# A change to a kernel

A Trainium2 kernel in raw Bass. Each change is traced through the code before it is run; then its result is given, and at the end why.

## The inputs

The reference program's inputs, by name, type and shape:

~~~text
x: float32 [8, 256, 256]
ctx_1024: float32 [8, 256, 256]
g_xattn: float32 [1]
g_ffn: float32 [1]
L0_xattn_Wq: float32 [256, 256]
L0_xattn_Wk: float32 [256, 256]
L0_xattn_Wv: float32 [256, 256]
L0_ffn_Wg: float32 [8, 256]
L0_ffn_W1: float32 [8, 512, 256]
L0_ffn_b1: float32 [8, 512]
L0_ffn_A1: float32 [8, 16, 256]
L0_ffn_B1: float32 [8, 512, 16]
L0_ffn_W2: float32 [8, 256, 512]
L0_ffn_b2: float32 [8, 256]
L0_ffn_A2: float32 [8, 16, 512]
L0_ffn_B2: float32 [8, 256, 16]
L0_ffn_W3: float32 [8, 512, 256]
L0_ffn_b3: float32 [8, 512]
L0_ffn_A3: float32 [8, 16, 256]
L0_ffn_B3: float32 [8, 512, 16]
~~~

## The kernel

This version passes the check below. Parts that the changes do not touch are left out, as marked.

~~~python
from contextlib import ExitStack
import numpy as np
import concourse.bass as bass
from concourse import mybir
F32 = mybir.dt.float32
F32R = mybir.dt.float32r
BF16 = mybir.dt.bfloat16
I32 = mybir.dt.int32
U32 = mybir.dt.uint32
ALU = mybir.AluOpType
ACT = mybir.ActivationFunctionType
AX = mybir.AxisListType.X
P = 128
B, S, D = 8, 256, 256
E, HID, R, K = 8, 512, 16, 2
TOK = B * S
NJ = TOK // P
CH = D // P
HC = HID // P
TPB = S // P
NT_SLOTS = TOK * K // P + E - 1
XBUF = 4
XRING = 3
KJ = K * NJ
JA = NJ - 2 * TPB
JB = NJ - JA
SPARE = JB + 1
NV = JA * K + E * SPARE
NA = NV - E * SPARE - E
KA, KB, KQ = K * JA, K * JB, 8
BRING = 4
BSLOT = (0, 1, 2, 0, 1, 3, 2, 0, 1, 3, 2, 0, 1, 3, 2, 0)
TURN = E // 2
FIXED = 6
SAFE = -(-(JA * P - (E - 1) * (P - 1)) // P)
EPS = 1e-5
GAMMA = 0.96875
KINDS = 3
WCOL = CH * HID
UNITS = 2 * KINDS
UC = WCOL // 2
LCOL = D + HID
LROWS = 3 * R
KEPT = 5
NSTAGE = 8
LAST_TWO = E * UNITS - 2
BCOL = 2 * HID + D
C_TRI, C_IOTA, C_SEG = 0, P, 2 * P
C_HI = 3 * P
C_TILE = C_HI + KJ
C_E = C_TILE + NT_SLOTS
C_P = C_E + E
C_PAD = C_P + 1
C_END = C_PAD + 1
def flamingo(nc, x, ctxT, wqkv, tables, mask, gates_in, w_all, lora, biases, wgT, ident_in, consts, out):
    xn2_d = nc.dram_tensor("xn2_rows", (TOK, D + K), F32, kind="Internal").ap()
    out_rows = out.rearrange("b s d -> (b s) d")
    lora_d = nc.dram_tensor("lora_parts", (E - KEPT, LROWS, KINDS * LCOL), F32, kind="Internal").ap()
    lora_rows = lora_d.rearrange("e (r a) c -> (e r) a c", a=3)
    whole = ExitStack()
    with whole:
        def sb(stack, name, shape, dt=F32):
            return stack.enter_context(nc.sbuf_tensor(name, shape, dt))
        def sem(name):
            return whole.enter_context(nc.semaphore(name))
        bank = [whole.enter_context(nc.psum_tensor(f"bank{i}", [P, 512], F32)) for i in range(8)]
        WH = sb(whole, "WH", [P, E * KINDS * WCOL], F32R)
        WL = sb(whole, "WL", [P, E * KINDS * WCOL], BF16)
# ... lines 69 to 109 left out
        LS = [sb(folds, f"LS{i}", [P, LCOL], F32R) for i in range(2)]
# ... lines 111 to 117 left out
        OHB = sb(late, "OHB", [P, K, E, JB], BF16); HB = sb(late, "HB", [P, E, NJ], BF16); HSB = sb(late, "HSB", [P, E, NJ], BF16)
        ZB = sb(late, "ZB", [P, E, JB]); PKB = sb(late, "PKB", [P, K, E, JB]); posB = sb(late, "posB", [P, K, JB])
        posiB = sb(late, "posiB", [P, KB], I32); sliB = sb(late, "sliB", [P, KB], I32); vliB = sb(late, "vliB", [P, KB], I32)
        slB = sb(late, "slB", [P, KB]); vlB = sb(late, "vlB", [P, KB])
        BSB = sb(late, "BSB", [P, KB, P], BF16)
        INB = sb(late, "INB", [P, KB, NV], BF16); ATB = sb(late, "ATB", [P, KB, NV], BF16); PPB = sb(late, "PPB", [P, KB, NV], BF16)
# ... lines 124 to 130 left out
        ETB = sb(late, "ETB", [1, NT_SLOTS - NA, E]); PVB = sb(late, "PVB", [1, NT_SLOTS - NA, E])
# ... lines 132 to 147 left out
        INA = sb(slots, "INA", [P, KA, NV], BF16); ATA = sb(slots, "ATA", [P, KA, NV], BF16); PPA = sb(slots, "PPA", [P, KA, NV], BF16)
        BSA = sb(slots, "BSA", [P, KA // KQ, P, KQ], BF16)
        slots.close()
        xh = [sb(tiles, f"xh{p}", [P, D], F32R) for p in range(2)]
        xl = [sb(tiles, f"xl{p}", [P, D], F32R) for p in range(2)]
        xb = [sb(tiles, f"xb{p}", [P, D], BF16) for p in range(2)]
        h1 = sb(tiles, "h1", [P, HID])
        g = sb(tiles, "g", [P, HID])
        gh = sb(tiles, "gh", [P, HID], F32R); gl = sb(tiles, "gl", [P, HID], F32R)
        gb = sb(tiles, "gb", [P, HID], BF16)
        ys = [sb(tiles, f"ys{p}", [P, D]) for p in range(2)]
        first = ExitStack()
        gidxA = sb(first, "gidxA", [P, NV], I32); sidxA = sb(first, "sidxA", [P, NV], U32)
        is1A = sb(first, "is1A", [P, NV]); is0A = sb(first, "is0A", [P, NV])
        valA = sb(first, "valA", [P, NV])
        BB = [sb(first, f"BB{r}", [P, BCOL]) for r in range(BRING)]
        first.close()
        BA = sb(tiles, "BA", [P, E, BCOL])
        tiles.close()
        gidxB, sidxB = cst[:, C_TRI:C_TRI + NV].bitcast(I32), cst[:, C_TRI + NV:C_TRI + 2 * NV].bitcast(U32)
        is1B, is0B = cst[:, C_SEG:C_SEG + NV], cst[:, C_SEG + NV:C_SEG + 2 * NV]
        s_waited = sem("s_waited")
        s_kw, s_ktab, s_vtab, s_tab, s_gin, s_cst = sem("s_kw"), sem("s_ktab"), sem("s_vtab"), sem("s_tab"), sem("s_gin"), sem("s_cst")
        s_xload, s_ctx = [sem(f"s_xload{r}") for r in range(XRING)], [sem(f"s_ctx{p}") for p in range(2)]
        s_stage = [sem(f"s_stage{i}") for i in range(NSTAGE)]
        s_lraw, s_lhi, s_lround = sem("s_lraw"), sem("s_lhi"), sem("s_lround")
        s_lstore = sem("s_lstore")
        s_lrest = [sem(f"s_lrest{i}") for i in (1, 2)]
        s_ls = [sem(f"s_ls{i}") for i in range(KINDS)]
        s_store, s_last = sem("s_store"), sem("s_last")
        s_eps, s_tg = sem("s_eps"), sem("s_tg")
        s_idle, s_lzero = sem("s_idle"), sem("s_lzero")
        s_unit, s_add, s_wh, s_wl = sem("s_unit"), sem("s_add"), sem("s_wh"), sem("s_wl")
        s_kproj, s_vproj, s_qproj = sem("s_kproj"), sem("s_vproj"), sem("s_qproj")
        s_krot, s_qrot, s_kT, s_qT, s_v = sem("s_krot"), sem("s_qrot"), sem("s_kT"), sem("s_qT"), sem("s_v")
        s_scores, s_ret, s_out, s_x2 = sem("s_scores"), sem("s_ret"), sem("s_out"), sem("s_x2")
        s_mv1, s_sd1, s_nm1, s_xn, s_xnTp, s_xnT = sem("s_mv1"), sem("s_sd1"), sem("s_nm1"), sem("s_xn"), sem("s_xnTp"), sem("s_xnT")
        s_mv2, s_sd2, s_nm2, s_xn2, s_xn2Tp, s_xn2T = (sem("s_mv2"), sem("s_sd2"), sem("s_nm2"), sem("s_xn2"), sem("s_xn2Tp"),
                                                 sem("s_xn2T"))
        s_logit, s_L = sem("s_logit"), sem("s_L")
        s_ln = sem("s_ln")
        s_top, s_two = sem("s_top"), sem("s_two")
        s_r = sem("s_r")
        s_bb, s_ba = [sem(f"s_bb{r}") for r in range(BRING)], [sem(f"s_ba{x}") for x in range(E)]
        s_h1b, s_h3b, s_b2g = sem("s_h1b"), sem("s_h3b"), sem("s_b2g")
        s_fixed, s_grid = sem("s_fixed"), sem("s_grid")
        s_oh, s_H, s_rank, s_slots = sem("s_oh"), sem("s_H"), sem("s_rank"), sem("s_slots")
        s_ind, s_bs, s_hi, s_pp = sem("s_ind"), sem("s_bs"), sem("s_hi"), sem("s_pp")
        s_rows, s_routed, s_eid, s_col = sem("s_rows"), sem("s_routed"), sem("s_eid"), sem("s_col")
        s_e2, s_dl, s_w = sem("s_e2"), sem("s_dl"), sem("s_w")
        s_gates, s_gates_d, s_g0, s_gs = sem("s_gates"), sem("s_gates_d"), sem("s_g0"), sem("s_gs")
        s_xg = [sem(f"s_xg{q}") for q in range(XBUF)]
        s_xT, s_xh, s_xl, s_xb = sem("s_xT"), sem("s_xh"), sem("s_xl"), sem("s_xb")
        s_h1, s_h3, s_silu, s_g = sem("s_h1"), sem("s_h3"), sem("s_silu"), sem("s_g")
        s_gT, s_gh, s_gl, s_gb = sem("s_gT"), sem("s_gh"), sem("s_gl"), sem("s_gb")
        s_y, s_ys = sem("s_y"), sem("s_ys")
        s_scat = [sem(f"s_scat{p}") for p in range(2)]
        block = whole.enter_context(nc.Block())
        pK, pQ, pV, pT, pS, pO = bank[:6]
        pW = bank[6:8]
        pL = pQ[:, 0:TPB * E]
        def batch_steps(step):
            for s in range(B):
                step(s, s % 2, s >= 1, s >= 2)
        def tile_steps(engine, step):
            for i in range(NT_SLOTS):
                step(i, i % XBUF, i == 0, i + 1 < NT_SLOTS)
        def half(s, u):
            return (s - u) // 2
        def pos_wait(eng, sm, val):
            if not isinstance(val, int) or val > 0:
                eng.wait_ge(sm, val)
        def stage_of(n):
            return n % NSTAGE if n < LAST_TWO else n - LAST_TWO
        def stage_loads(n):
            return n // NSTAGE + (1 if n < LAST_TWO else 2)
        def stage_last(n):
            return n - NSTAGE if n < LAST_TWO else n - UNITS
        def ls_of(s, kind):
            if s == E - 1 and kind == KINDS - 1:
                return 0, s * KINDS + 1
            return kind, (s - 1) * KINDS + kind + 1
        def bias_loads(i):
            return 16 * BSLOT[:i + 1].count(BSLOT[i])
        def settle(eng):
            eng.sem_inc(s_waited, 1)
        idle_x = tA[:].rearrange("p m t -> p (m t)").bitcast(BF16)
        lspace = lambda e: WH[:, e * KINDS * WCOL:e * KINDS * WCOL + KINDS * LCOL]
        lraw = lspace(KEPT - 1).bitcast(F32)
        lpart = [lspace(KEPT + i) for i in range(3)]
        lA = [(k * LCOL, k * LCOL + (D if k < 2 else HID)) for k in range(KINDS)]
        lB = [(lA[k][1], (k + 1) * LCOL) for k in range(KINDS)]
        spare_w = WH[:, (E - 1) * KINDS * WCOL:E * KINDS * WCOL]
        class carve:
            at = 0
        def spare(n, dt):
            words = -(-n * (2 if dt == BF16 else 4) // 32) * 8
            part = spare_w[:, carve.at:carve.at + words].bitcast(dt)
            carve.at += words
            return part[:, 0:n]
        trimA, onesA = spare(P, BF16), spare(P, BF16)
        OHA = spare(K * E * JA, BF16).rearrange("p (k e j) -> p k e j", k=K, e=E)
        HA, HSA = spare(E * NJ, BF16), spare(E * NJ, BF16)
        HA3 = HA.rearrange("p (e j) -> p e j", e=E)
        ZA = spare(E * JA, F32).rearrange("p (e j) -> p e j", e=E)
        PKA = spare(K * E * JA, F32).rearrange("p (k e j) -> p k e j", k=K, e=E)
        posA = spare(KA, F32).rearrange("p (k j) -> p k j", k=K)
        posiA, sliA, vliA = spare(KA, I32), spare(KA, I32), spare(KA, I32)
        slA, vlA = spare(KA, BF16), spare(KA, BF16)
        tiA, tsA, F9 = spare(E, I32), spare(E, I32), spare(E + 1, F32)
        c5 = spare(E, F32)
        cFA = spare(E, F32)
        ETA = spare(NA * E, F32).rearrange("p (i e) -> p i e", e=E)
        efA = spare(NA, F32)
        dlA, e2A, denA, waA, wbA = (spare(JA, F32) for _ in range(5))
        viA, gofA, nhA = spare(NV, I32), spare(NV, F32), spare(NV, F32)
        kj1 = spare(KJ, BF16)
        junk, junk2 = spare(1, F32), spare(1, F32)
        kjA = spare(KA * NV, BF16).rearrange("p (w v) -> p w v", v=NV)
        slots_x = last_low.rearrange("p (s w) -> p s w", w=KQ)
        w_dst = lambda t, e, m: t[:, bass.ds((e * UNITS + m) * UC, UC)]
        @block.sync
        def _(sp):
            def load_x(t):
                sp.dma_start(xs[t][:], x[t]).then_inc(s_xload[t], 16)
            def load_ctx(t, u):
                sp.dma_start(cx[u][:], ctxT[t]).then_inc(s_ctx[u], 16)
            def load_factors(s, u, kind):
                lb, before = ls_of(s, kind)
                pos_wait(sp, s_unit, 2 * before)
                cols = slice(kind * LCOL, (kind + 1) * LCOL)
                if s == 0:
                    sp.wait_ge(s_lzero, kind + 1)
                if s >= KEPT:
                    if s == KEPT and kind == 0:
                        sp.wait_ge(s_lstore, 3 * 16)
                    sp.dma_start(LS[lb][0:LROWS, :].bitcast(F32), lora_d[s - KEPT, :, cols]).then_inc(s_ls[lb], 3 * 16)
                    return
                for part in range(3):
                    if s == 0 and kind == 0:
                        if part == 0:
                            sp.wait_ge(s_lhi, 1)
                        else:
                            sp.wait_ge(s_lround, part)
                            sp.wait_ge(s_lrest[part - 1], KINDS)
                    sp.dma_start(LS[lb][part * R:(part + 1) * R, :].bitcast(F32), lpart[part][s * R:(s + 1) * R, cols].bitcast(F32)
                                 ).then_inc(s_ls[lb], 16)
            def load_weights(s, u, kind):
                for m in (2 * kind, 2 * kind + 1):
                    n = s * UNITS + m
                    pos_wait(sp, s_wl, stage_last(n) + 1)
                    b = stage_of(n)
                    sp.dma_start(stage[b][:, :], w_all[s, m]).then_inc(s_stage[b], 16)
            def load_units(s, u, kind):
                load_factors(s, u, kind)
                if s > 0:
                    load_weights(s, u, kind)
            load_x(0)
            sp.dma_start(cx[0][:], ctxT[0]).then_inc(s_ctx[0], 16)
            sp.dma_start(wq[:, 1], wqkv[:, 1]).then_inc(s_kw, 16)
            sp.dma_start(tab_k, tables[:, 2:4]).then_inc(s_ktab, 16)
            sp.dma_start(ident[:], ident_in).then_inc(s_vtab, 16)
            sp.dma_start(wq[:, 2], wqkv[:, 2]).then_inc(s_vtab, 16)
            sp.dma_start(lraw, lora).then_inc(s_lraw, 16)
            sp.dma_start(wq[:, 0], wqkv[:, 0]).then_inc(s_tab, 16)
            sp.dma_start(tab_q[:], tables[:, 0:2]).then_inc(s_tab, 16)
            sp.dma_start(msk, mask).then_inc(s_tab, 16)
            sp.dma_start(wg[:], wgT).then_inc(s_tab, 16)
            load_x(1)
            load_ctx(1, 1)
            sp.dma_start(cst[:], consts).then_inc(s_cst, 16)
            for kind in range(KINDS):
                load_weights(0, 0, kind)
            for s in range(E - 1):
                for kind in range(KINDS):
                    load_units(s, s % 2, kind)
            def load_biases(i):
                r = BSLOT[i]
                if i == 0:
                    sp.wait_ge(s_eid, 1)
                e = sp.value_load(eid[0:1, i:i + 1], min_val=0, max_val=E - 1)
                if i == 0:
                    sp.wait_ge(s_scores, B)
                elif i == 1:
                    sp.wait_ge(s_out, B)
                    sp.wait_ge(s_xg[0], 16)
                elif i == 2:
                    sp.wait_ge(s_xg[2], 16)
                    sp.wait_ge(s_x2, B)
                    sp.wait_ge(s_last, 16)
                    sp.wait_ge(s_xn2, B)
                elif i < 5:
                    sp.wait_ge(s_h3b, i - 2)
                    sp.wait_ge(s_b2g, i - 2)
                elif i == 5:
                    sp.wait_ge(s_logit, B)
                    sp.wait_ge(s_store, 32 * B - 16)
                else:
                    sp.wait_ge(s_h3b, i - BRING + 1)
                    sp.wait_ge(s_b2g, i - BRING + 1)
                if i == 4:
                    sp.wait_ge(s_scat[0], 16)
                if i > BRING:
                    sp.wait_ge(s_scat[(i - BRING - 1) % 2], 16 * ((i - BRING - 1) // 2 + 1))
                sp.dma_start(BB[r][:], biases[bass.ds(e, 1), :].to_broadcast([P, BCOL])).then_inc(s_bb[r], 16)
            load_units(E - 1, 1, 0)
            load_factors(E - 1, 1, 1)
            load_biases(0)
            sp.wait_ge(s_x2, B)
            sp.dma_start(out_rows[(B - 1) * S:B * S, 0:D].rearrange("(t p) d -> p t d", p=P), x2[:]).then_inc(s_last, 16)
            load_biases(1)
            load_weights(E - 1, 1, 1)
            load_units(E - 1, 1, 2)
            for i in range(2, NA):
                load_biases(i)
            for ex in range(E):
                i = NA + ex
                if ex == 0:
                    sp.wait_ge(s_eid, 2)
                    sp.wait_ge(s_routed, 2)
                    sp.wait_ge(s_gates_d, 32)
                    sp.wait_ge(s_h3b, NA - 2)
                    sp.wait_ge(s_b2g, NA - 2)
                if ex == E - TURN:
                    sp.wait_ge(s_h3b, NA)
                    sp.wait_ge(s_b2g, NA)
                sp.wait_ge(s_scat[(i - BRING - 1) % 2], 16 * ((i - BRING - 1) // 2 + 1))
                sp.dma_start(BA[:, (ex + TURN) % E, :], biases[ex:ex + 1, :].to_broadcast([P, BCOL])).then_inc(s_ba[ex], 16)
            sp.wait_ge(s_scat[0], 16 * ((NT_SLOTS + 1) // 2))
            sp.wait_ge(s_scat[1], 16 * (NT_SLOTS // 2))
        @block.tensor
        def _(pe):
            def keep_clock(n, src, dst=pW[0]):
                for _ in range(n):
                    nc.tensor.matmul(dst[:, :], src[:, 0:P], src[:, 0:512], start=True, stop=True)
            pe.wait_ge(s_idle, 1)
            keep_clock(12, idle_x)
            pe.wait_ge(s_kw, 16)
            def unit(s, u, m):
                kind, n = m // 2, s * UNITS + m
                lb, before = ls_of(s, kind)
                if m % 2 == 0:
                    pe.wait_ge(s_ls[lb], 3 * 16 * (s + 1 if lb == kind else E + 1))
                pos_wait(pe, s_add, n - 1)
                L = LS[lb]
                if kind < 2:
                    c = m % 2
                    last = nc.tensor.matmul(pW[m % 2][:, :], L[:, c * P:(c + 1) * P], L[:, D:LCOL], start=True, stop=True)
                else:
                    for h in range(2):
                        c = 2 * (m % 2) + h
                        last = nc.tensor.matmul(pW[m % 2][:, h * D:(h + 1) * D], L[:, c * P:(c + 1) * P], L[:, HID:LCOL],
                                                start=True, stop=True)
                last.then_inc(s_unit, 1)
            def transposes(src, sig, dst=pT):
                for t in range(TPB):
                    for c in range(CH):
                        last = nc.tensor.transpose(dst[:, c * S + t * P:c * S + (t + 1) * P], src[:, t, c * P:(c + 1) * P],
                                                   ident[:])
                last.then_inc(sig, 1)
            def scores(s):
                pe.wait_ge(s_kT, 2 * s)
                pe.wait_ge(s_qT, 2 * s)
                for kb in range(TPB):
                    o, n = kb * S, S - kb * P
                    for m in range(2):
                        last = nc.tensor.matmul(pS[:, o:o + n], kT[:, m, kb * P:(kb + 1) * P], qT[:, m, kb * P:S],
                                                start=(m == 0), stop=(m == 1))
                last.then_inc(s_scores, 1)
            def logits(b, dst):
                pe.wait_ge(s_xn2T, b + 1)
                pos_wait(pe, s_L, b)
                for t in range(TPB):
                    for c in range(CH):
                        last = nc.tensor.matmul(dst[:, t * E:(t + 1) * E], xn2T[:, c, t * P:(t + 1) * P], wg[:, c, :],
                                                start=(c == 0), stop=(c == CH - 1))
                last.then_inc(s_logit, 1)
            def attend(s, vv):
                pe.wait_ge(s_ret, s)
                pe.wait_ge(s_v, s)
                pos_wait(pe, s_x2, s - 1)
                nc.tensor.matmul(pO[:, 0:D], ret[:, 0:P], vv[:, 0, :], start=True, stop=True)
                nc.tensor.matmul(pO[:, D:2 * D], ret[:, P:2 * P], vv[:, 0, :], start=True, stop=False)
                nc.tensor.matmul(pO[:, D:2 * D], ret[:, 2 * P:3 * P], vv[:, 1, :], start=False, stop=True
                                 ).then_inc(s_out, 1)
            def step(s, u, two, three):
                def units(*ms):
                    if two:
                        for m in ms:
                            unit(s - 1, 1 - u, m)
                pe.wait_ge(s_ctx[u], 16 * (half(s, u) + 1))
                pos_wait(pe, s_krot, s)
                for m in range(2):
                    for c in range(CH):
                        last = nc.tensor.matmul(pK[:, m * S:(m + 1) * S], wq[:, 1, c, m * P:(m + 1) * P], cx[u][:, c, :],
                                                start=(c == 0), stop=(c == CH - 1))
                last.then_inc(s_kproj, 1)
                if three:
                    pe.wait_ge(s_xn2, s - 1)
                    transposes(xn2, s_xn2Tp)
                if two:
                    scores(s)
                units(0, 1)
                if three:
                    pe.wait_ge(s_qrot, s)
                    logits(s - 2, pL)
                if two:
                    attend(s, v[1 - u])
                else:
                    pe.wait_ge(s_vtab, 2 * 16)
                if three:
                    pe.wait_ge(s_xn2T, s - 1)
                pe.wait_ge(s_xn, s + 1)
                transposes(xn, s_xnTp)
                units(2, 3)
                if not two:
                    pe.wait_ge(s_tab, 4 * 16)
                pe.wait_ge(s_xnT, s + 1)
                pos_wait(pe, s_qrot, s)
                pos_wait(pe, s_L, s - 1)
                for m in range(2):
                    for c in range(CH):
                        last = nc.tensor.matmul(pQ[:, m * S:(m + 1) * S], wq[:, 0, c, m * P:(m + 1) * P], xnT[:, c, :],
                                                start=(c == 0), stop=(c == CH - 1))
                last.then_inc(s_qproj, 1)
                pos_wait(pe, s_v, s)
                for t in range(TPB):
                    for c in range(CH):
                        last = nc.tensor.matmul(pV[:, t * D:(t + 1) * D], cx[u][:, c, t * P:(t + 1) * P], wq[:, 2, c, :],
                                                start=(c == 0), stop=(c == CH - 1))
                last.then_inc(s_vproj, 1)
                if s == B - 1:
                    ranks(1, pK, trimA, onesA, HA, HSA)
                units(4, 5)
            def ranks(n, dst, tri, ones, H, HS):
                pe.wait_ge(s_krot, B)
                pe.wait_ge(s_H, n)
                nc.tensor.matmul(dst[:, 0:P], tri, H, start=True, stop=False)
                nc.tensor.matmul(dst[:, 0:P], ones, HS, start=False, stop=True).then_inc(s_rank, 1)
            batch_steps(step)
            pe.wait_ge(s_xn2, B - 1)
            transposes(xn2, s_xn2Tp)
            scores(B)
            pe.wait_ge(s_qrot, B)
            logits(B - 2, pL)
            for c in range(KA // KQ):
                pe.wait_ge(s_hi, c + 1)
                pe.wait_ge(s_pp, c + 1)
                pe.wait_ge(s_bs, c + 1)
                for w in range(KQ):
                    kj = c * KQ + w
                    nc.tensor.matmul(pK[:, P:P + NV], BSA[:, c, :, w], ATA[:, kj, :], start=(kj == 0), stop=False)
                    last = nc.tensor.matmul(pK[:, P:P + NV], BSA[:, c, :, w], PPA[:, kj, :], start=False, stop=(kj == KA - 1))
                last.then_inc(s_slots, 1)
            attend(B, v[1])
            unit(E - 1, 1, 0)
            unit(E - 1, 1, 1)
            keep_clock(5, WL, pS)
            pX, pH1, pH3, pG, pY = bank[0], bank[1], bank[2], bank[3], bank[4]
            def x_transposes(i, q):
                pe.wait_ge(s_xg[q], 16 * ((i - q) // XBUF + 1))
                if i > 0:
                    pe.wait_ge(s_xh, i)
                    pe.wait_ge(s_xb, i)
                    pe.wait_ge(s_xl, i)
                for c in range(CH):
                    last = nc.tensor.transpose(pX[:, c * P:(c + 1) * P], xg[q][:, c * P:(c + 1) * P], ident[:])
                last.then_inc(s_xT, 1)
            def up(dst, i, p, e, kind, sig):
                pos_wait(pe, s_h1b if kind == 0 else s_h3b, i)
                for part, (lhs, W, ready) in enumerate(((xh, WH, s_xh), (xl, WH, s_xl), (xb, WL, s_xb))):
                    if kind == 0:
                        pe.wait_ge(ready, i + 1)
                    for c in range(CH):
                        last = nc.tensor.matmul(dst[:, :], lhs[p][:, c * P:(c + 1) * P],
                                                W[:, bass.ds(e * (UNITS * UC) + (2 * kind + c) * UC, HID)],
                                                start=(part == 0 and c == 0), stop=(part == 2 and c == CH - 1))
                last.then_inc(sig, 1)
            def g_transposes(i):
                pe.wait_ge(s_g, i + 1)
                for c in range(HC):
                    last = nc.tensor.transpose(pG[:, c * P:(c + 1) * P], g[:, c * P:(c + 1) * P], ident[:])
                last.then_inc(s_gT, 1)
            def down(i, e):
                pos_wait(pe, s_ys, i)
                for part, (lhs, W, ready) in enumerate(((gh, WH, s_gh), (gl, WH, s_gl), (gb, WL, s_gb))):
                    pe.wait_ge(ready, i + 1)
                    for c in range(HC):
                        last = nc.tensor.matmul(pY[:, 0:D], lhs[:, c * P:(c + 1) * P],
                                                W[:, bass.ds(e * (UNITS * UC) + 4 * UC + c * D, D)],
                                                start=(part == 0 and c == 0), stop=(part == 2 and c == HC - 1))
                last.then_inc(s_y, 1)
            regs = [pe.alloc_register(f"expert{q}") for q in range(XBUF)]
            def expert(q):
                return pe.snap(regs[q], min_val=0, max_val=E - 1)
            def read_expert(i, q):
                if i in (0, NA):
                    pe.wait_ge(s_eid, 1 if i < NA else 2)
                pe.reg_load(regs[q], eid[0:1, i:i + 1])
            def tile(i, q, first, more):
                p = q % 2
                up(pH1, i, p, expert(q), 0, s_h1)
                if not first:
                    g_transposes(i - 1)
                if more:
                    x_transposes(i + 1, (q + 1) % XBUF)
                if first:
                    pe.wait_ge(s_wl, (E - 2) * UNITS + 4)
                up(pH3, i, p, expert(q), 1, s_h3)
                if more:
                    read_expert(i + 1, (q + 1) % XBUF)
                if not first:
                    if i == 1:
                        pe.wait_ge(s_wl, (E - 1) * UNITS)
                    down(i - 1, expert((q - 1) % XBUF))
                if i == 0:
                    unit(E - 1, 1, 2)
                    unit(E - 1, 1, 3)
                if i == 1:
                    unit(E - 1, 1, 4)
                    unit(E - 1, 1, 5)
                    pe.wait_ge(s_xn2, B)
                    transposes(xn2, s_xn2Tp, pO)
                if i == 2:
                    logits(B - 1, pO)
                if i == 4:
                    pe.wait_ge(s_top, 2 * B)
# ... lines 575 to 594 left out
        def _(act):
# ... lines 596 to 599 left out
            def store_factors(part):
                act.wait_ge(s_lhi, 1)
                if part > 0:
                    act.wait_ge(s_lround, part)
                    act.wait_ge(s_lrest[part - 1], KINDS)
                act.dma_start(lora_rows[:, part, :], lpart[part][KEPT * R:E * R, :].bitcast(F32)).then_inc(s_lstore, 16)
            def round_factors():
                act.wait_ge(s_lraw, 16)
                nc.scalar.activation(lpart[0], lraw, ACT.Copy).then_inc(s_lhi, 1)
            def pair_factors():
                for part, cols in ((1, lB), (2, lA)):
                    for a, b in cols:
                        last = nc.scalar.activation(lpart[part][:, a:b], lraw[:, a:b], ACT.Copy)
                    last.then_inc(s_lround, 1)
            def weight_hi(s, u, m):
                act.wait_ge(s_add, s * UNITS + m + 1)
                nc.scalar.activation(w_dst(WH, s, m), stage[stage_of(s * UNITS + m)][:, :], ACT.Copy).then_inc(s_wh, 1)
            def normal(src, rs, nm, dst, sig):
                for t in range(TPB):
                    last = nc.scalar.activation(dst[:, t, :], src[:, t, :], ACT.Identity, scale=rs[:, t:t + 1],
                                                bias=nm[:, t:t + 1])
                last.then_inc(sig, 1)
            def first_two(b):
                act.wait_ge(s_top, 2 * b + 2)
                nc.scalar.activation(M2[:, b * TPB:(b + 1) * TPB, :], M8[:, :, 0:K], ACT.Copy).then_inc(s_two, 1)
                nc.scalar.activation(idxf[:, :, b * TPB:(b + 1) * TPB], I8[:, :, 0:K].rearrange("p t k -> p k t"), ACT.Copy
                                     ).then_inc(s_two, 1)
            def copy_xn2T(src):
                nc.scalar.activation(xn2T[:].rearrange("p c t -> p (c t)"), src[:, :], ACT.Copy).then_inc(s_xn2T, 1)
            def next_batch(t, u):
                r = t % XRING
                pos_wait(act, s_x2, t - XRING + 1)
                act.dma_start(xs[r][:] if r < 2 else xs[r], x[t]).then_inc(s_xload[r], 16)
                act.dma_start(cx[u][:], ctxT[t]).then_inc(s_ctx[u], 16)
            def store_rows(b):
                rows = bass.ds(b * S, S)
                act.wait_ge(s_x2, b + 1)
                act.wait_ge(s_xn2, b + 1)
                if b < B - 1:
                    act.dma_start(out_rows[rows, 0:D].rearrange("(t p) d -> p t d", p=P), x2[:]).then_inc(s_store, 16)
                act.dma_start(xn2_d[rows, 0:D].rearrange("(t p) d -> p t d", p=P), xn2[:]).then_inc(s_store, 16)
            def deviation(b):
                act.wait_ge(s_mv2, b + 1)
                nc.scalar.activation(sd2[:], mv2[:, :, 1], ACT.Sqrt, bias=eps_t[:]).then_inc(s_sd2, 1)
            def gates(n, wa, wb, j0, j1):
                act.wait_ge(s_w, n + 1)
                for k, w in enumerate((wa, wb)):
                    nc.scalar.activation(gate[:, j0:j1, k], w, ACT.Copy, scale=tg[:, 1:2]).then_inc(s_gates, 1)
                act.wait_ge(s_gates, K * n)
                act.dma_start(xn2_d[j0 * P:j1 * P, D:D + K].rearrange("(j p) k -> p j k", p=P), gate[:, j0:j1, :]
                              ).then_inc(s_gates_d, 16)
# ... lines 651 to 720 left out
            def x_parts(i, p):
                act.wait_ge(s_xT, i + 1)
                pos_wait(act, s_h3, i - 1)
                nc.scalar.activation(xh[p][:], pX[:, 0:D], ACT.Copy).then_inc(s_xh, 1)
                nc.scalar.activation(xb[p][:], pX[:, 0:D], ACT.Copy).then_inc(s_xb, 1)
            def g_high(i):
                act.wait_ge(s_gT, i + 1)
                pos_wait(act, s_y, i)
                nc.scalar.activation(gh[:], pG[:, :], ACT.Copy).then_inc(s_gh, 1)
            def g_short(i):
                act.wait_ge(s_gh, i + 1)
                nc.scalar.activation(gb[:], gh[:].bitcast(F32), ACT.Copy).then_inc(s_gb, 1)
            def first_gate(i, q, v):
                act.wait_ge(s_xg[q], 16 * ((i - q) // XBUF + 1))
                pos_wait(act, s_gs, i)
                is0 = is0A if i < NA else is0B
                nc.scalar.activation(g0, is0[:, bass.ds(v, 1)], ACT.Copy, scale=xg[q][:, D:D + 1]).then_inc(s_g0, 1)
            def both_gates(i, q, v):
                is1 = is1A if i < NA else is1B
                act.wait_ge(s_g0, i + 1)
                pos_wait(act, s_ys, i - XBUF + 1)
                nc.scalar.activation(gs[q], is1[:, bass.ds(v, 1)], ACT.Identity, scale=xg[q][:, D + 1:D + 2], bias=g0
                                     ).then_inc(s_gs, 1)
            places = [None, None]
            def read_places(i):
                if i == 0:
                    act.wait_ge(s_routed, 1)
                if i == NA:
                    act.wait_ge(s_routed, 2)
                    act.wait_ge(s_eid, 2)
                places[0] = act.value_load(vid[0:1, i:i + 1], min_val=0, max_val=NV - 1)
                if i > NA:
                    places[1] = act.value_load(bid[0:1, i - 1:i], min_val=0, max_val=E - 1)
            def scaled_bias(i, q, at):
# ... lines 755 to 763 left out
                if i >= 2:
                    act.wait_ge(s_scat[p], 16 * half(i, p))
                nc.scalar.activation(ys[p][:], b2, ACT.Copy, scale=gs[q]).then_inc(s_b2g, 1)
            def tile(i, q, first, more):
# ... lines 768 to 821 left out
        def _(pool):
            def weight_lo(s, u, m):
                pool.wait_ge(s_wh, s * UNITS + m + 1)
                nc.gpsimd.tensor_tensor(w_dst(WL, s, m), stage[stage_of(s * UNITS + m)][:, :], w_dst(WH, s, m).bitcast(F32),
                                        ALU.subtract).then_inc(s_wl, 1)
            def rotated(dst, sig):
                nc.gpsimd.tensor_tensor(dst[:, 0, :], tA[:, 0, :], tB[:, 1, :], ALU.subtract).then_inc(sig, 1)
                nc.gpsimd.tensor_tensor(dst[:, 1, :], tA[:, 1, :], tB[:, 0, :], ALU.add).then_inc(sig, 1)
# ... lines 830 to 854 left out
            def place(i):
                return pool.value_load(vid[0:1, i:i + 1], min_val=0, max_val=NV - 1)
            def one_column(dst, src, i, v):
                nc.gpsimd.tensor_copy(dst[:, i:i + 1], src[:, bass.ds(v, 1)]).then_inc(s_col, 1)
                column[0] += 1
                pool.wait_ge(s_col, column[0])
# ... lines 861 to 880 left out
            def scatter(i):
# ... lines 882 to 888 left out
                else:
                    pool.wait_ge(s_scat[1 - p], 16 * ((i + p) // 2))
                pool.wait_ge(s_ys, i + 1)
                nc.gpsimd.indirect_dma_start(out=out_rows, out_offset=bass.IndirectOffsetOnAxis(ap=cols[:, i:i + 1], axis=0),
                                             in_=ys[p][:], in_offset=None, bounds_check=TOK - 1,
                                             oob_is_err=False, compute_op=ALU.add).then_inc(s_scat[p], 16)
            pool.wait_ge(s_eid, 1)
            v1 = place(1)
# ... lines 897 to 913 left out
        def _(dve):
            def add(s, u, m):
                n = s * UNITS + m
                b = stage_of(n)
                dve.wait_ge(s_unit, n + 1)
                dve.wait_ge(s_stage[b], 16 * stage_loads(n))
                nc.vector.tensor_tensor(stage[b][:, :], pW[m % 2][:, :], stage[b][:, :], ALU.add).then_inc(s_add, 1)
            def rotate(bankt, which, row, sig=None):
                dst = (tA, tB)[row]
                t = (tab_k if which == 2 else tab_q)[:, row, :].unsqueeze(1).to_broadcast([P, 2, S])
                last = nc.vector.tensor_tensor(dst[:], bankt[:, :].rearrange("p (m t) -> p m t", m=2), t, ALU.mult)
                if sig is not None:
                    last.then_inc(sig, 1)
            norms = [0]
            def sums(src, st):
                for t in range(TPB):
                    last = nc.vector.bn_stats(st[:, t, :], src[:, t, :])
                last.then_inc(s_ln, 1)
                norms[0] += 1
                return norms[0]
            def variance(st, mv, sig, n):
                dve.wait_ge(s_ln, n)
                for t in range(TPB):
                    last = nc.vector.bn_aggr(mv[:, t, :], st[:, t, :])
                last.then_inc(sig, 1)
            def scale(sd, rs):
                nc.vector.reciprocal(rs[:], sd[:]).then_inc(s_ln, 1)
                norms[0] += 1
                return norms[0]
            def shift(mv, rs, nm, sig, n):
                dve.wait_ge(s_ln, n)
                for t in range(TPB):
                    last = nc.vector.tensor_scalar(nm[:, t:t + 1], mv[:, t, 0:1], rs[:, t:t + 1], -1.0, ALU.mult, ALU.mult)
                last.then_inc(sig, 1)
# ... lines 948 to 953 left out
            def factor_rests():
                dve.wait_ge(s_lhi, 1)
                for part, a, b in [(1, a, b) for a, b in lA] + [(2, *lB[0])]:
                    nc.vector.tensor_tensor(lpart[part][:, a:b], lraw[:, a:b], lpart[0][:, a:b].bitcast(F32), ALU.subtract
                                            ).then_inc(s_lrest[part - 1], 1)
            early_sums = [0]
            def row_maxima(b, src):
                dve.wait_ge(s_logit, b + 1)
                nc.vector.tensor_copy(L8[:], src[:, 0:TPB * E].rearrange("p (t e) -> p t e", t=TPB)).then_inc(s_L, 1)
            def sorted_eight(b):
                dve.wait_ge(s_L, b + 1)
                pos_wait(dve, s_two, 2 * b)
                for t in range(TPB):
                    last = nc.vector.max(M8[:, t, :], L8[:, t, :])
                last.then_inc(s_top, 1)
            def indices(b):
                dve.wait_ge(s_top, 2 * b + 1)
                for t in range(TPB):
                    last = nc.vector.max_index(I8[:, t, :], M8[:, t, :], L8[:, t, :])
                last.then_inc(s_top, 1)
            def masked(s):
                dve.wait_ge(s_scores, s)
                pos_wait(dve, s_out, s - 1)
                nc.vector.tensor_tensor(ret[:, 0:2 * P], pS[:, 0:2 * P], msk, ALU.mult)
                nc.vector.tensor_tensor(ret[:, 2 * P:3 * P], pS[:, 2 * P:3 * P], msk[:, 0:P], ALU.mult).then_inc(s_ret, 1)
            def residual(s, src):
                pos_wait(dve, s_store, 32 * (s - 1))
                dve.wait_ge(s_out, s)
                nc.vector.scalar_tensor_tensor(x2[:].rearrange("p t d -> p (t d)"), pO[:, :], tg[:, 0:1],
                                               src[:, :, :].rearrange("p t d -> p (t d)"), ALU.mult, ALU.add
                                               ).then_inc(s_x2, 1)
            col = lambda c, n: cst[:, c:c + n]
            def early_counts():
                dve.wait_ge(s_fixed, FIXED)
                dve.wait_ge(s_two, 2 * (B - 2))
                nc.vector.tensor_tensor(OHA, col(C_E, E).unsqueeze(1).unsqueeze(3).to_broadcast([P, K, E, JA]),
                                        idxf[:, :, 0:JA].unsqueeze(2).to_broadcast([P, K, E, JA]), ALU.is_equal).then_inc(s_oh, 1)
                dve.wait_ge(s_oh, 1)
                nc.vector.tensor_tensor(HA3[:, :, 0:JA], OHA[:, 0], OHA[:, 1], ALU.add).then_inc(s_oh, 1)
                dve.wait_ge(s_oh, 2)
                nc.vector.tensor_tensor_scan(HSA, col(C_SEG, P), HA, 0.0, ALU.mult, ALU.add).then_inc(s_H, 1)
# ... lines 995 to 1046 left out
            def then(ins):
                done[0] += 1
                ins.then_inc(s_r, 1)
                dve.wait_ge(s_r, done[0])
            def pair_gates(n, e2, den, wa, wb):
                dve.wait_ge(s_e2, 2 * n)
                then(nc.vector.reciprocal(wa, den))
                nc.vector.tensor_tensor(wb, e2, wa, ALU.mult).then_inc(s_w, 1)
            def beside(chained, other):
                done[0] += 1
                chained.then_inc(s_r, 1)
                other()
                dve.wait_ge(s_r, done[0])
            dve.wait_ge(s_rank, 1)
            R = pK[:, 0:P].rearrange("p (e j) -> p e j", e=E)
# ... lines 1062 to 1098 left out
            def row_numbers(vi, gidx, src):
                then(nc.vector.tensor_scalar(vi, src, float(2 * TOK - P), None, ALU.add))
                nc.vector.tensor_scalar(gidx, vi, TOK - 1, None, ALU.bitwise_and).then_inc(s_rows, 1)
            def row_kinds(n, val, gidx, gof, nh, sidx, is0, is1):
                dve.wait_ge(s_rows, n)
                nc.vector.tensor_copy(gof, gidx)
                then(nc.vector.tensor_scalar(nh, val, P - 0.5, None, ALU.is_lt))
                nc.vector.scalar_tensor_tensor(sidx, nh, col(C_PAD, 1), gof, ALU.mult, ALU.add)
                then(nc.vector.tensor_scalar(is1, val, TOK + P - 0.5, None, ALU.is_ge))
                nc.vector.scalar_tensor_tensor(is0, val, P - 0.5, is1, ALU.is_ge, ALU.subtract).then_inc(s_routed, 1)
# ... lines 1109 to 1136 left out
            RB = pO[:, 0:P].rearrange("p (e j) -> p e j", e=E)
            def late_places():
                dve.wait_ge(s_rank, 2)
                nc.vector.tensor_scalar(tiB[:], RB[0:1, :, NJ - 1], float(P - 1), None, ALU.add)
                then(nc.vector.scalar_tensor_tensor(ZB[:], base9[:, 0:E].unsqueeze(2).to_broadcast([P, E, JB]), float(P),
                                                    RB[:, :, 1:JB + 1], ALU.mult, ALU.add))
                then(nc.vector.tensor_tensor(PKB[:], OHB[:], ZB[:].unsqueeze(1).to_broadcast([P, K, E, JB]), ALU.mult))
                then(nc.vector.reduce_sum(posB[:], PKB[:].rearrange("p k e j -> p k j e"), axis=AX))
            def late_slots():
                then(nc.vector.tensor_copy(posiB[:], posB[:].rearrange("p k j -> p (k j)")))
                nc.vector.tensor_scalar(vliB[:], posiB[:], 7, None, ALU.arith_shift_right)
                then(nc.vector.tensor_scalar(sliB[:], posiB[:], P - 1, None, ALU.bitwise_and))
                nc.vector.tensor_copy(vlB[:], vliB[:])
                then(nc.vector.tensor_copy(slB[:], sliB[:]))
            def late_rows():
                nc.vector.tensor_tensor(INB[:], cst[:, C_IOTA:C_IOTA + NV].unsqueeze(1).to_broadcast([P, KB, NV]),
                                        vlB[:].unsqueeze(2).to_broadcast([P, KB, NV]), ALU.is_equal).then_inc(s_ind, 1)
                dve.wait_ge(s_ind, KA // KQ + 1)
                kjv = kjB[:].rearrange("p k j -> p (k j)").unsqueeze(2).to_broadcast([P, KB, NV])
                nc.vector.tensor_tensor(ATB[:], INB[:], kjv, ALU.mult).then_inc(s_hi, 1)
            def late_columns():
                nc.vector.tensor_tensor(BSB[:], cst[:, C_IOTA:C_IOTA + P].unsqueeze(1).to_broadcast([P, KB, P]),
                                        slB[:].unsqueeze(2).to_broadcast([P, KB, P]), ALU.is_equal).then_inc(s_bs, 1)
            def late_totals():
                then(nc.vector.tensor_scalar(tsB[:], tiB[:], 7, None, ALU.arith_shift_right))
                nc.vector.tensor_copy(ntB[:], tsB[:])
                nc.vector.memset(cF9[:, 0:1], 0.0)
                then(nc.vector.tensor_tensor(cF9[:, 1:E + 1], base9[0:1, 1:E + 1], c5B[:], ALU.subtract))
                then(nc.vector.tensor_scalar(tk9[:], cF9[:], float(NA), None, ALU.min))
                then(nc.vector.tensor_tensor(tk[:], tk9[:, 1:E + 1], tk9[:, 0:E], ALU.subtract))
                then(nc.vector.tensor_tensor(nb[:], ntB[:], tk[:], ALU.subtract))
                then(nc.vector.tensor_scalar(nb[:], nb[:], 1.0, None, ALU.max))
                then(nc.vector.tensor_tensor_scan(cB[:], one9[0:1, 0:E], nb[:], 0.0, ALU.mult, ALU.add))
            def late_shifts():
                nc.vector.tensor_tensor(d1[:], base9[0:1, 0:E], tk[:], ALU.add)
                then(nc.vector.tensor_tensor(cBx[:], cB[:], nb[:], ALU.subtract))
                then(nc.vector.tensor_tensor(dD[:], d1[:], cBx[:], ALU.subtract))
                then(nc.vector.tensor_tensor(dE[:, 0:E - 1], dD[:, 1:E], dD[:, 0:E - 1], ALU.subtract))
                then(nc.vector.tensor_tensor(ETB[:], tile_row[:, 0:NT_SLOTS - NA].unsqueeze(2).to_broadcast([1, NT_SLOTS - NA, E]),
                                             cB[:].unsqueeze(1).to_broadcast([1, NT_SLOTS - NA, E]), ALU.is_ge))
            def late_tiles():
                nc.vector.tensor_tensor(PVB[:, :, 0:E - 1], ETB[:, :, 0:E - 1],
                                        dE[:, 0:E - 1].unsqueeze(1).to_broadcast([1, NT_SLOTS - NA, E - 1]), ALU.mult)
                then(nc.vector.reduce_sum(efB[:], ETB[:], axis=AX))
                then(nc.vector.reduce_sum(rvB[:], PVB[:, :, 0:E - 1], axis=AX))
                then(nc.vector.tensor_scalar(eid[:, NA:NT_SLOTS], efB[:], float(E - 1), None, ALU.min))
                nc.vector.tensor_scalar(bfB[:], eid[:, NA:NT_SLOTS], float(TURN), None, ALU.add)
                then(nc.vector.scalar_tensor_tensor(vfB[:], rvB[:], dD[:, 0:1], tile_row[:, 0:NT_SLOTS - NA], ALU.add, ALU.add))
                nc.vector.tensor_scalar(bid[:, NA:NT_SLOTS], bfB[:], E - 1, None, ALU.bitwise_and)
                nc.vector.tensor_scalar(vid[:, NA:NT_SLOTS], vfB[:], float(NV - 1), None, ALU.min).then_inc(s_eid, 1)
            def late_values():
                dve.wait_ge(s_slots, KA // KQ + 1)
                then(nc.vector.tensor_tensor(valB[:], pW[0][:, 0:NV], valA[:], ALU.add))
                row_numbers(viB[:], gidxB, valB[:])
# ... lines 1191 to 1236 left out
            def x_rest(i, p):
                dve.wait_ge(s_xh, i + 1)
                dve.wait_ge(s_xb, i + 1)
                nc.vector.tensor_tensor(xl[p][:], pX[:, 0:D], xh[p][:].bitcast(F32), ALU.subtract).then_inc(s_xl, 1)
            def g_rest(i):
                dve.wait_ge(s_gh, i + 1)
                nc.vector.tensor_tensor(gl[:], pG[:, :], gh[:].bitcast(F32), ALU.subtract).then_inc(s_gl, 1)
            def biased(dst, src, i, x, kind, ready, sig):
                dve.wait_ge(ready, i + 1)
                cols_of = slice(kind * HID, (kind + 1) * HID)
                b = BB[BSLOT[i]][:, cols_of] if i < NA else BA[:, bass.ds(x, 1), cols_of].rearrange("p o h -> p (o h)")
                nc.vector.tensor_tensor(dst[:], src[:, :], b, ALU.add).then_inc(sig, 1)
            def product(i, x):
                biased(g, pH3, i, x, 1, s_h3, s_h3b)
                dve.wait_ge(s_silu, i + 1)
                dve.wait_ge(s_h3b, i + 1)
                nc.vector.tensor_tensor(g[:], g[:], h1[:], ALU.mult).then_inc(s_g, 1)
            def result(i, q):
                p = q % 2
                dve.wait_ge(s_y, i + 1)
                dve.wait_ge(s_b2g, i + 1)
                nc.vector.scalar_tensor_tensor(ys[p][:], pY[:, 0:D], gs[q], ys[p][:], ALU.mult, ALU.add).then_inc(s_ys, 1)
# ... lines 1259 to 1296 left out
def routing_constants():
    c = np.zeros((P, C_END), np.float32)
    p = np.arange(P)
    c[:, C_TRI:C_TRI + P] = p[:, None] < p[None, :]
    c[:, C_IOTA:C_IOTA + P] = p[None, :]
    c[:, C_SEG:C_SEG + P] = (p % NJ != 0)[None, :]
    c[:, C_HI:C_HI + KJ] = np.arange(KJ)[None, :]
    c[:, C_TILE:C_TILE + NT_SLOTS] = np.arange(NT_SLOTS)[None, :]
    c[:, C_E:C_E + E] = np.arange(E)[None, :]
    c[:, C_P] = p
    c[:, C_PAD] = TOK + p
    return c
def kernel(**inputs):
# ... lines 1310 to 1338 left out
    args = [nc.dram_tensor(k, v.shape, mybir.dt.from_np(v.dtype), kind="ExternalInput").ap() for k, v in arrays.items()]
    out = nc.dram_tensor("out", (B, S, D), F32, kind="ExternalOutput").ap()
# ... lines 1341 to 1344 left out
~~~

## The check

Each version is built for the chip and then run in the instruction-level simulator with its race detector on. The run must end, and the outputs must be finite and agree with the reference within bounds. A version can fail by a data race, a semaphore race, a deadlock, NaN or inf, wrong values, a read of memory that it has not written, or a refusal by the build. The simulator fills memory that was never written with NaN and refuses most reads of bytes that still belong to an earlier tile.

## Change 1, to the kernel above

~~~diff
--- before.py
+++ after.py
@@ -348,7 +348,7 @@
                 if i == 4:
                     sp.wait_ge(s_scat[0], 16)
                 if i > BRING:
-                    sp.wait_ge(s_scat[(i - BRING - 1) % 2], 16 * ((i - BRING - 1) // 2 + 1))
+                    sp.wait_ge(s_xl, i)
                 sp.dma_start(BB[r][:], biases[bass.ds(e, 1), :].to_broadcast([P, BCOL])).then_inc(s_bb[r], 16)
             load_units(E - 1, 1, 0)
             load_factors(E - 1, 1, 1)
@@ -371,7 +371,7 @@
                 if ex == E - TURN:
                     sp.wait_ge(s_h3b, NA)
                     sp.wait_ge(s_b2g, NA)
-                sp.wait_ge(s_scat[(i - BRING - 1) % 2], 16 * ((i - BRING - 1) // 2 + 1))
+                sp.wait_ge(s_xl, i)
                 sp.dma_start(BA[:, (ex + TURN) % E, :], biases[ex:ex + 1, :].to_broadcast([P, BCOL])).then_inc(s_ba[ex], 16)
             sp.wait_ge(s_scat[0], 16 * ((NT_SLOTS + 1) // 2))
             sp.wait_ge(s_scat[1], 16 * (NT_SLOTS // 2))
~~~

### Trace

1. Hunk 1, inside `load_biases(i)` on SP: for `i > BRING` the wait on `s_scat[(i-5) % 2]` becomes `sp.wait_ge(s_xl, i)`; it gates the DMA into `BB[BSLOT[i]]`. Hunk 2, in the loop over `ex`: the same swap gates the DMA into `BA[:, (ex+TURN) % E]`. No shape, bank or tag changes.

2. Constants: NJ = 16, JA = 12, JB = 4, SPARE = 5, NV = 24 + 40 = 64, NA = 64 - 40 - 8 = 16, NT_SLOTS = 32 + 7 = 39, TURN = 4, BCOL = 1280. Hunk 1 covers i = 5..15, hunk 2 covers i = 16..23.

3. Semaphore meaning. `s_xl` rises only in `x_rest`, once per tile on DVE, so `s_xl >= i` means tiles 0..i-1 have their `xl`. One engine raises it, by 1, in order; no printed line clears it. The old wait meant the scatter of tile i-5 had landed. `s_scat` keeps its other waiters, including the two at SP's end (16*20 and 16*19).

4. Can SP wait for ever? Tile i's bias now needs `xl` of tile i-1. PE's `x_transposes(i-1)` sits in its tile i-2, after `up(pH1, i-2)` and `g_transposes(i-3)`. The first waits `s_h1b >= i-2`, the second needs `g` of tile i-3; both use biases up to i-3. `x_parts(i-1)` waits `s_h3 >= i-2`, again older. `biased` h1 of tile i-1 cannot stand before `x_rest(i-1)`, because `s_h1` needs the `xl` part of `up`. For i = 5, tile 4's `xl` needs nothing from bias 5. No printed cycle.

5. The late experts are chosen at run time: does a late tile need a BA row not yet loaded? `nb` is raised to at least 1 by `late_totals`, so tile 16+t has expert at most t, and row t is load i = 16+t. For the last, i = 23, `xl` of tile 22 depends on experts up to 6 at most. The `s_ba` waits in `scaled_bias` and DVE's `tile` are left out; the printed order shows no cycle.

6. BB reuse. BSLOT has 3 at i = 5, 9, 13; 2 at 2, 6, 10, 14; 0 at 3, 7, 11, 15; 1 at 4, 8, 12. From i = 6 the distance is 4. The kept waits `s_h3b >= i-3` and `s_b2g >= i-3` finish tile i-4: i = 6 waits 3, i = 10 waits 7, i = 15 waits 12. The h1 bias read stands before the h3 read of its tile. The Trainium skill calls the VectorE and ScalarE queues strict FIFO.

7. First write of slot 3, at i = 5: the old wait asked for tile 0's scatter. At i = 4 SP already did `sp.wait_ge(s_scat[0], 16)`, and the `s_logit` and `s_store` waits stand. Nothing is lost there.

8. BA overlies the `first` stack. Its five NV-wide arrays take 320 words, then BB0 starts; BA slot 4 begins at word 5120 and covers BB3's tail (words 5120..5439). That is ex = 0, held by `s_h3b` and `s_b2g >= 14`; BB3's last tile is 13. `s_b2g >= 14` itself includes tile 13's `act.wait_ge(s_scat[p], 16*half(13,1))`, 96, which is tile 11, exactly the dropped wait. Slots 5 to 7 lie past BB, and the earlier data is held by `s_routed`, `s_eid` and `s_gates_d`.

9. The tight one is ex = 4, i = 20, slot 0 over `gidxA`, `sidxA`, `is1A`, `is0A`, `valA`. The old wait was tile 15's scatter, the last reader of `sidxA` columns. `s_b2g >= 16` closes `is0A`/`is1A`, since the scaled bias reads `gs`; `s_routed >= 2` closes `valA`; the gather of tile 15 precedes its own `xl`, closing `gidxA`.

10. Does `s_xl >= 20` order the `sidxA` copy of column 15? Tile 19's `xl` needs ACT's `x_parts(19)`, work of about ACT's tile 18. If tile 17's scaled bias precedes it, that waits `s_scat[1] >= 16*half(17,1) = 128`, which is tile 15's scatter. Alternatively the column is copied with the gather. The bodies of ACT's `tile`, `gather` and `scatter` are partly left out, so this is not proven; the pipeline order supports it.

11. BA slots 1 to 3 at ex = 5..7 cover only BB0 to BB3, all read by the `s_h3b`/`s_b2g >= 16` waits at ex = 4.

12. Weighing: no certain fault appears. The waits on bias consumers remain and the swapped wait appears mostly to pace the DMAs. The riskiest access is the i = 20 load over `sidxA`, ordered most plausibly by tile 17's scatter wait before `xl` of tile 19. A race there is the leading alternative. A pass is expected.

Verdict before the run: it passes the check (chance of passing: 77 in 100).

### Result

The version failed with a data race.

~~~text
RaceCondition: Single-core race (core 0)
WRITE(BA) without proper synchronization with prior op READ(sidxA) which is Pool instruction #162, but this WRITE is only synchronized with Pool instructions through #160. The current op is SDMA packets on HWDGE queue of SP (qSPDynamicHW) engines 0,1,2,3,4,5,6,7,8,9,10,11,12,13,14,15 (#137 on engine 0).
Prior Instruction I-9557 :  PL TensorCopy out=[dt.uint32@cols_set+15:[[39, 128], [1, 1]]] in=[dt.uint32@sidxA_set:R[Pool_tmp_9560][[64, 128], [1, 1]]]  update:S[s_col]++1
Current Instruction I-526 :  SP DMACopy wait:S[s_xl]>=20 out=[dt.float32@BA_set:[[10240, 128], [1, 1280]]] in=[dt.float32@biases_in_set+5120:[[0, 128], [1, 1280]]] queue=qSPDynamicHW mode=Copy oob_is_err=True cce_op=AluOpType.bypass single_packet=False ant_dge_precooked=True  update:S[s_ba4]+=16
~~~

## Trying a fix

Steps 9, 10 and 12 name this access: SP's `BA` write after `s_xl>=20` is ordered through Pool #160, while the `sidxA` copy to column 15 is #162. The second hunk dropped the order. Tile 15's scatter, which reads that column, must again precede load 20: `s_scat[1]` at 128.

~~~diff
--- before.py
+++ after.py
@@ -370,4 +370,5 @@
                     sp.wait_ge(s_b2g, NA - 2)
                 if ex == E - TURN:
+                    sp.wait_ge(s_scat[(NA - 1) % 2], 16 * ((NA - 1) // 2 + 1))
                     sp.wait_ge(s_h3b, NA)
                     sp.wait_ge(s_b2g, NA)
~~~

Tile 15's scatter is the eighth on `s_scat[1]`, so 128 puts the column 15 copy before slot 0 is overwritten. Later scatters wait for it, so the count cannot race, and the old code had the same wait at i = 20, so no new cycle arises. Slots 1 to 3 cover only `BB` data closed by the waits for 16. The other loads keep `s_xl`. A fault hidden at i = 21 to 23 is the remaining, small risk. Chance of passing: 93 in 100.

The patched version passed the check.

The run confirms that the wait restored at `i = 20` cures this race; the patched version was not run on a chip. It puts back the old wait for load 20 and gives up the freedom to start that load before tile 15's scatter lands; loads 21 to 23 stand behind it on SP and so wait for that scatter too. "must again precede" is too strong: only the copy has to come first, and a wait on `s_col` would do, though its count rests on lines left out.

## Why change 1 failed

A load over another buffer has to be ordered after that buffer's last reader. Before the change the scatter's completion gave this, since the scatter reads the copied column of `cols` and `one_column` waits `s_col` after each copy. The `xl` of tile 19, which is what `s_xl >= 20` asks for, does not need tile 15's scatter. On a chip (not run), bias words could replace the row indices before the copy; the Trainium skill calls unsynchronized access to the same memory a real hazard.

The trace in hindsight. Step 10 reached the exact pair and then closed it on "the pipeline order supports it". It assumed that tile 17's scaled bias stands before tile 19's `x_parts` on ACT. Its number, 128, is right, but no printed line places that wait ahead of `xl`. Its other way out, that the column is copied with the gather, is ruled out by the message: tile 15's gather comes before `s_xl >= 20`, and the copy is not ordered before it.

The printed waits test it: `x_parts(19)` waits `s_xT` at 20 and `s_h3` at 18; `x_transposes(19)` waits its gather and the `xh`, `xb`, `xl` of tile 18. On PE it stands after `down(16)`, which waits `s_ys >= 16`, and that count comes before tile 15's scatter. The kept `s_b2g >= 16` reaches only `s_scat[1]` at 16*half(15,1) = 112, tile 13's scatter. Step 9 had already named the old wait as guarding `sidxA`, and no kept wait replaces it. But it called tile 15's scatter the last reader of `sidxA`: the scatter reads `cols`, and the reader in the message is Pool's copy from `sidxA` into it.

Step 12's "appears mostly to pace the DMAs" is therefore false for ex = 4. The overlap sums in steps 8 and 9 recount correctly, and step 8's 96 does match the wait dropped at ex = 0.

To carry over. When a wait on a consumer's completion is swapped for one on another pipeline stage, find for each buffer under the overwritten slot the last reads and writes, and a printed chain from each of them to the new semaphore or to another wait that is kept; a likely pipeline order is not such a chain.
